# Row groups regrouped across four quarters of the matrix, with x kept resident as the residual, two-row interleaved transposes, and stores issued once per pair of groups

A Trainium2 kernel in raw Bass, reviewed for correctness before it was run.

## The reference

~~~python
import numpy as np
import jax
import jax.numpy as jnp
def _softmax(x, axis=-1):
    return jax.nn.softmax(x, axis=axis)
def _gelu(x):
    return jax.nn.gelu(x, approximate=True)
def _silu(x):
    return jax.nn.silu(x)
def _sigmoid(x):
    return jax.nn.sigmoid(x)
def _layernorm(x, axis=-1, eps=1e-05):
    m = jnp.mean(x, axis=axis, keepdims=True)
    v = jnp.var(x, axis=axis, keepdims=True)
    return (x - m) / jnp.sqrt(v + eps)
def _scatter_add(tgt, idx, src, axis=0):
    return tgt.at[idx].add(src)
def _segment_sum(src, seg, n):
    return jax.ops.segment_sum(src, seg, n)
kernel_name = 'mk_adj_resnorm_d1_adj_r2_e74a3f'
def setup_inputs(seed: int=0):
    np.random.seed(seed)
    _w = jnp.asarray
    def _rec_inputs():
        import jax
        import jax.numpy as jnp
        _gk = jax.random.key(seed)
        x = -0.000929 + 1 * jax.random.normal(jax.random.fold_in(_gk, 1), (8192, 64), jnp.float32)
        _w = (1.0 + jnp.arange(8192, dtype=jnp.float32)) ** (-0.5)
        _w = _w / _w.mean()
        _pij = jnp.clip(0.000488281 * _w[:, None] * _w[None, :], 0.0, 1.0)
        _a = jax.random.uniform(jax.random.fold_in(_gk, 2), (8192, 8192)) < _pij
        _a = jnp.logical_or(_a, jnp.eye(8192, dtype=bool))
        _af = _a.astype(jnp.float32)
        _af = _af * jax.random.uniform(jax.random.fold_in(_gk, 3), (8192, 8192), jnp.float32, 0.05, 1)
        adj = _af
        return (x, adj)
    x, adj = _rec_inputs()
    def _L0_gnn_setup():
        import jax, jax.numpy as jnp
        import numpy as np
        P_DROP = 0.1
        key = jax.random.key(seed)
        k1, k2, k3 = jax.random.split(key, 3)
        N, D = (8192, 64)
        x = jax.random.normal(k1, (N, D), dtype=jnp.float32)
        adj = jax.random.uniform(k2, (N, N), dtype=jnp.float32)
        u = jax.random.uniform(k3, (N, D), dtype=jnp.float32)
        return {'x': x, 'adj': adj, 'u': u}
    _L0_gnn_all = _L0_gnn_setup()
    _L0_gnn_in = {k: v for k, v in _L0_gnn_all.items() if k in ('u',)}
    del _L0_gnn_all
    return {'x': x, 'adj': adj, 'L0_gnn_u': _L0_gnn_in['u']}
def reference(x, adj, L0_gnn_u):
    import jax
    import jax.numpy as jnp
    def _L0_gnn_ref(x, adj, u):
        import jax, jax.numpy as jnp
        import numpy as np
        P_DROP = 0.1
        keep = (u >= P_DROP).astype(x.dtype)
        x_drop = x * keep / (1.0 - P_DROP)
        return jnp.matmul(adj, x_drop)
    x = _layernorm(x + _L0_gnn_ref(x, adj, L0_gnn_u), axis=-1)
    return x
_drawn_inputs = setup_inputs
def setup_inputs(seed=0):
    import zlib
    import numpy as np
    out = dict(_drawn_inputs(seed))
    spreads = {}
    factors = {}
    for name, (base, spread) in spreads.items():
        noise = np.random.default_rng([zlib.crc32(name.encode()), seed]).standard_normal(out[name].shape)
        drawn = base * np.exp(spread * noise) if base else spread * noise
        out[name] = jnp.asarray(drawn.astype(out[name].dtype))
    for name, factor in factors.items():
        out[name] = (out[name] * factor).astype(out[name].dtype)
    return out
~~~

## The kernel before

This version passed the check below.

~~~python
from contextlib import ExitStack
import concourse.bass as bass
from concourse import mybir
F32 = mybir.dt.float32
ALU = mybir.AluOpType
P = 128
Q = 4
B = 32
P_DROP = 0.1
EPS = 1e-5
def build(nc, x, adj, u, out):
    N, D = x.shape
    ROWS = 512
    G = N // ROWS
    KQ = N // Q
    KC = 512
    C = KQ // KC
    J = KC // B
    TH = ROWS // B // 2
    UNITS = 2 * C
    RING = 4
    W = ROWS // P
    LOADED = 16 * Q
    assert G % 2 == 0 and UNITS % RING == 0 and C % 2 == 0 and 2 * D == P
    adj_v = adj.rearrange("(g t r) (q k) -> g q r t k", g=G, r=B, q=Q)
    x_v = x.rearrange("(q k s) d -> q s k d", q=Q, s=B)
    u_v = u.rearrange("(q k s) d -> q s k d", q=Q, s=B)
    x_rows = x.rearrange("(g p w) d -> g p (w d)", g=G, w=W)
    out_rows = out.rearrange("(g p w) d -> g p (w d)", g=G, w=W)
    with ExitStack() as ctx:
        def sb(name, shape):
            return ctx.enter_context(nc.sbuf_tensor(name, shape, F32))
        def psum(name, shape):
            return ctx.enter_context(nc.psum_tensor(name, shape, F32))
        def sem(name):
            return ctx.enter_context(nc.semaphore(name))
        adj_in = sb("adj_in", [P, RING, TH * KC])
        adj_t = sb("adj_t", [P, 2, J * ROWS])
        x_drop = sb("x_drop", [P, C * J, D])
        u_sb = sb("u_sb", [P, C * J, D])
        fold = sb("fold", [P, D])
        sums = sb("sums", [P, ROWS])
        x_res = sb("x_res", [P, 2, W * D])
        h = sb("h", [P, 2, W * D])
        stats = sb("stats", [P, W, 6])
        mean_var = sb("mean_var", [P, 2, W, 2])
        var_eps = sb("var_eps", [P, 2, W])
        neg_half = sb("neg_half", [P, W])
        rstd = sb("rstd", [P, W])
        y = sb("y", [P, 2, W * D])
        acc = [psum(f"acc{i}", [P, 512]) for i in range(2)]
        agg = psum("agg", [P, 512])
        adj_loaded = [sem(f"adj_loaded{i}") for i in range(RING)]
        x_loaded = sem("x_loaded")
        x_dropped = sem("x_dropped")
        unit_turned = sem("unit_turned")
        chunk_used = sem("chunk_used")
        sums_copied = sem("sums_copied")
        agg_ready = sem("agg_ready")
        res_loaded = [sem(f"res_loaded{i}") for i in range(2)]
        h_ready = sem("h_ready")
        stats_ready = sem("stats_ready")
        stats_aggregated = sem("stats_aggregated")
        var_ready = sem("var_ready")
        rstd_ready = sem("rstd_ready")
        centred = sem("centred")
        h_free = sem("h_free")
        out_stored = [sem(f"out_stored{i}") for i in range(2)]
        fold_step = sem("fold_step")
        const_ready = sem("const_ready")
        def load_units(eng, quads, g, units, first):
            for n in units:
                if not first or n >= RING:
                    eng.wait_ge(unit_turned, g * UNITS + n - RING + 1)
                c, half = n // 2, n % 2
                for q in quads:
                    dst = adj_in[q * B:(q + 1) * B, n % RING, :].rearrange("p (t k) -> p t k", t=TH)
                    src = adj_v[g, q, :, half * TH:(half + 1) * TH, c * KC:(c + 1) * KC]
                    eng.dma_start(dst, src).then_inc(adj_loaded[n % RING], 16)
        def load_stream(eng, quads):
            load_units(eng, quads, 0, range(2), True)
            for q in quads:
                eng.dma_start(x_drop[q * B:(q + 1) * B, :, :], x_v[q]).then_inc(x_loaded, 16)
                eng.dma_start(u_sb[q * B:(q + 1) * B, :, :], u_v[q]).then_inc(x_loaded, 16)
            load_units(eng, quads, 0, range(2, UNITS), True)
            with eng.Fori(1, G) as g:
                load_units(eng, quads, g, range(UNITS), False)
        block = ctx.enter_context(nc.Block())
        @block.sync
        def _(sp):
            load_stream(sp, (0, 1))
        @block.scalar
        def _(act):
            load_stream(act, (2, 3))
        @block.vector
        def _(dve):
            def turn_units(g, units, first):
                for n in units:
                    c, half = n // 2, n % 2
                    dve.wait_ge(adj_loaded[n % RING], (g * (UNITS // RING) + n // RING + 1) * LOADED)
                    if half == 0 and (not first or c >= 2):
                        dve.wait_ge(chunk_used, g * C + c - 1)
                    src = adj_in[:, n % RING, :].rearrange("p (t j r) -> p t j r", t=TH, j=J)
                    dst = adj_t[:, c % 2, :].rearrange("p (j t r) -> p t j r", j=J, r=B)
                    nc.vector.transpose(dst[:, half * TH:(half + 1) * TH], src).then_inc(unit_turned, 1)
            def copy_sums(g, b):
                dve.wait_ge(chunk_used, (g + 1) * C)
                nc.vector.tensor_copy(sums[:, :], acc[b][:, :]).then_inc(sums_copied, 1)
            def add_residual(g, b):
                dve.wait_ge(agg_ready, g + 1)
                dve.wait_ge(res_loaded[b], (g - b) * 8 + 16)
                dve.wait_ge(h_free, g + 1)
                nc.vector.scalar_tensor_tensor(out=h[:, b, :], in0=agg[:, 0:W * D], scalar=1.0 / (1.0 - P_DROP),
                                               in1=x_res[:, b, :], op0=ALU.mult, op1=ALU.add).then_inc(h_ready, 1)
            def row_stats(b):
                for w in range(W):
                    nc.vector.bn_stats(out=stats[:, w, :], in_=h[:, b, w * D:(w + 1) * D]).then_inc(stats_ready, 1)
            def aggregate_stats(b):
                for w in range(W):
                    nc.vector.bn_aggr(out=mean_var[:, b, w, :], in_=stats[:, w, :]).then_inc(stats_aggregated, 1)
            def add_eps(b):
                nc.vector.tensor_scalar(var_eps[:, b, :], mean_var[:, b, :, 1], EPS, None, ALU.add).then_inc(var_ready, 1)
            def group(g, b):
                turn_units(g, range(0, 2), False)
                copy_sums(g - 1, 1 - b)
                turn_units(g, range(2, 4), False)
                add_residual(g - 1, 1 - b)
                dve.wait_ge(h_ready, g)
                turn_units(g, range(4, 5), False)
                row_stats(1 - b)
                dve.wait_ge(stats_ready, g * W)
                turn_units(g, range(5, 6), False)
                aggregate_stats(1 - b)
                dve.wait_ge(stats_aggregated, g * W)
                turn_units(g, range(6, 7), False)
                add_eps(1 - b)
                turn_units(g, range(7, UNITS), False)
            turn_units(0, range(2), True)
            dve.wait_ge(x_loaded, 2 * Q * 16)
            for c in range(C):
                steps = slice(c * J, (c + 1) * J)
                nc.vector.scalar_tensor_tensor(out=x_drop[:, steps, :], in0=u_sb[:, steps, :], scalar=P_DROP,
                                               in1=x_drop[:, steps, :], op0=ALU.is_ge,
                                               op1=ALU.mult).then_inc(x_dropped, 1)
            turn_units(0, range(2, UNITS), True)
            group(1, 1)
            with dve.Fori(1, G // 2) as pair:
                group(2 * pair, 0)
                group(2 * pair + 1, 1)
            copy_sums(G - 1, 1)
            add_residual(G - 1, 1)
            dve.wait_ge(h_ready, G)
            row_stats(1)
            dve.wait_ge(stats_ready, G * W)
            aggregate_stats(1)
            dve.wait_ge(stats_aggregated, G * W)
            add_eps(1)
        @block.tensor
        def _(pe):
            def contract(g, b, chunks, first=False, bank_used=True):
                for c in chunks:
                    pe.wait_ge(unit_turned, g * UNITS + 2 * c + 2)
                    if first:
                        pe.wait_ge(x_dropped, c + 1)
                    if c == 0 and bank_used:
                        pe.wait_ge(sums_copied, g - 1)
                    for j in range(J):
                        half = j % 2
                        last = nc.tensor.matmul(acc[b][half * D:(half + 1) * D, :], x_drop[:, c * J + j, :],
                                                adj_t[:, c % 2, j * ROWS:(j + 1) * ROWS],
                                                start=(c == 0 and j < 2), stop=(c == C - 1 and j >= J - 2))
                    last.then_inc(chunk_used, 1)
            def fold_halves(g):
                pe.wait_ge(sums_copied, g + 1)
                for w in range(W):
                    last = nc.tensor.matmul(agg[:, w * D:(w + 1) * D],
                                            sums[:, :].rearrange("k (p w) -> k w p", w=W)[:, w, :], fold[:, :],
                                            start=True, stop=True)
                last.then_inc(agg_ready, 1)
            def group(g, b):
                contract(g, b, range(0, 1))
                fold_halves(g - 1)
                contract(g, b, range(1, C))
            contract(0, 0, range(C), first=True, bank_used=False)
            contract(1, 1, range(0, 1), bank_used=False)
            pe.wait_ge(const_ready, 1)
            fold_halves(0)
            contract(1, 1, range(1, C))
            with pe.Fori(1, G // 2) as pair:
                group(2 * pair, 0)
                group(2 * pair + 1, 1)
            fold_halves(G - 1)
        @block.gpsimd
        def _(pool):
            def load_residual(g, b, first):
                if not first:
                    pool.wait_ge(h_ready, g - 1)
                pool.dma_start(x_res[:, b, :], x_rows[g]).then_inc(res_loaded[b], 16)
            def normalise(g, b, first):
                pool.wait_ge(var_ready, g + 1)
                nc.gpsimd.tensor_tensor(rstd[:, :], var_eps[:, b, :], neg_half[:, :], ALU.pow).then_inc(rstd_ready, 1)
                if not first:
                    pool.wait_ge(out_stored[b], (g - b) * 8)
                y_rows = y[:, b, :].rearrange("p (w d) -> p w d", w=W)
                nc.gpsimd.tensor_tensor(y_rows, h[:, b, :].rearrange("p (w d) -> p w d", w=W),
                                        mean_var[:, b, :, 0:1].broadcast_to([P, W, D]),
                                        ALU.subtract).then_inc(centred, 1)
                pool.wait_ge(rstd_ready, g + 1)
                pool.wait_ge(centred, g + 1)
                last = nc.gpsimd.tensor_tensor(y_rows, y_rows, rstd[:, :].rearrange("p (w d) -> p w d", d=1).broadcast_to([P, W, D]),
                                               ALU.mult)
                last.then_inc(h_free, 1)
                pool.wait_ge(h_free, g + 3)
                pool.dma_start(out_rows[g], y[:, b, :]).then_inc(out_stored[b], 16)
            pool.sem_inc(h_free, 2)
            load_residual(0, 0, True)
            load_residual(1, 1, True)
            nc.gpsimd.memset(fold[:, :], 0.0).then_inc(fold_step, 1)
            nc.gpsimd.memset(neg_half[:, :], -0.5).then_inc(fold_step, 1)
            pool.wait_ge(fold_step, 2)
            nc.gpsimd.affine_select(out=fold[:, :], in_=fold[:, :], compare_op=ALU.not_equal, fill=1.0, base=0,
                                    pattern=[[-1, D]], channel_multiplier=1).then_inc(fold_step, 1)
            pool.wait_ge(fold_step, 3)
            nc.gpsimd.affine_select(out=fold[:, :], in_=fold[:, :], compare_op=ALU.not_equal, fill=1.0, base=-D,
                                    pattern=[[-1, D]], channel_multiplier=1).then_inc(const_ready, 1)
            for b in range(2):
                normalise(b, b, True)
                load_residual(b + 2, b, False)
            with pool.Fori(1, G // 2 - 1) as pair:
                for b in range(2):
                    normalise(2 * pair + b, b, False)
                    load_residual(2 * pair + b + 2, b, False)
            for b in range(2):
                normalise(G - 2 + b, b, False)
            for b in range(2):
                pool.wait_ge(out_stored[b], G // 2 * 16)
def kernel(x, adj, L0_gnn_u):
    import numpy as np
    import concourse.bacc as bacc
    from concourse.bass_utils import run_bass_kernel_spmd
    nc = bacc.Bacc("TRN2", target_bir_lowering=False, num_devices=1)
    arrays, args = {}, []
    for name, a in (("x", x), ("adj", adj), ("u", L0_gnn_u)):
        a = np.ascontiguousarray(a)
        arrays[name] = a
        args.append(nc.dram_tensor(name, a.shape, mybir.dt.from_np(a.dtype), kind="ExternalInput").ap())
    out = nc.dram_tensor("out", x.shape, F32, kind="ExternalOutput").ap()
    build(nc, *args, out)
    r = run_bass_kernel_spmd(nc, [arrays], core_ids=[0])
    return r.results[0]["out"]
~~~

## The change

The rewrite builds each group of 512 output rows from four 128-row slices, one per quarter of the matrix. The rows of a group then land on the same partitions that already hold them in the resident copy of x. The residual is read straight from `x_sb`, so the per-group residual loads disappear. Loads of x and u and stores of the result move two adjacent rows per descriptor, and one set of four stores serves two groups. The adjacency ring becomes eight smaller slots, each turned by two stride-2 block transposes.

~~~diff
--- before.py
+++ after.py
@@ -9,39 +9,40 @@
 P_DROP = 0.1
 EPS = 1e-5
 def build(nc, x, adj, u, out):
     N, D = x.shape
-    ROWS = 512
-    G = N // ROWS
+    G = 16
+    ROWS = N // G
+    RP = ROWS // Q
+    TB = RP // B
     KQ = N // Q
     KC = 512
     C = KQ // KC
     J = KC // B
-    TH = ROWS // B // 2
-    UNITS = 2 * C
-    RING = 4
+    E = 2
+    UNITS = C * Q
+    RING = 8
     W = ROWS // P
     LOADED = 16 * Q
-    assert G % 2 == 0 and UNITS % RING == 0 and C % 2 == 0 and 2 * D == P
-    adj_v = adj.rearrange("(g t r) (q k) -> g q r t k", g=G, r=B, q=Q)
-    x_v = x.rearrange("(q k s) d -> q s k d", q=Q, s=B)
-    u_v = u.rearrange("(q k s) d -> q s k d", q=Q, s=B)
-    x_rows = x.rearrange("(g p w) d -> g p (w d)", g=G, w=W)
-    out_rows = out.rearrange("(g p w) d -> g p (w d)", g=G, w=W)
+    assert ROWS == 512 and G % 2 == 0 and UNITS % RING == 0 and C % 2 == 0 and 2 * D == P and W == TB
+    adj_v = adj.rearrange("(a g t r) (q k) -> g a q r t k", a=Q, t=TB, r=B, q=Q)
+    x_v = x.rearrange("(q k s e) d -> q s k (e d)", q=Q, s=B, e=E)
+    u_v = u.rearrange("(q k s e) d -> q s k (e d)", q=Q, s=B, e=E)
+    out_v = out.rearrange("(q k s e) d -> q s k (e d)", q=Q, s=B, e=E)
+    STEPS = C * J
     with ExitStack() as ctx:
         def sb(name, shape):
             return ctx.enter_context(nc.sbuf_tensor(name, shape, F32))
         def psum(name, shape):
             return ctx.enter_context(nc.psum_tensor(name, shape, F32))
         def sem(name):
             return ctx.enter_context(nc.semaphore(name))
-        adj_in = sb("adj_in", [P, RING, TH * KC])
+        adj_in = sb("adj_in", [P, RING, TB * KC])
         adj_t = sb("adj_t", [P, 2, J * ROWS])
-        x_drop = sb("x_drop", [P, C * J, D])
-        u_sb = sb("u_sb", [P, C * J, D])
+        x_sb = sb("x_sb", [P, STEPS * D])
+        x_drop = sb("x_drop", [P, STEPS * D])
         fold = sb("fold", [P, D])
         sums = sb("sums", [P, ROWS])
-        x_res = sb("x_res", [P, 2, W * D])
         h = sb("h", [P, 2, W * D])
         stats = sb("stats", [P, W, 6])
         mean_var = sb("mean_var", [P, 2, W, 2])
         var_eps = sb("var_eps", [P, 2, W])
@@ -56,36 +57,35 @@
         unit_turned = sem("unit_turned")
         chunk_used = sem("chunk_used")
         sums_copied = sem("sums_copied")
         agg_ready = sem("agg_ready")
-        res_loaded = [sem(f"res_loaded{i}") for i in range(2)]
         h_ready = sem("h_ready")
         stats_ready = sem("stats_ready")
         stats_aggregated = sem("stats_aggregated")
         var_ready = sem("var_ready")
         rstd_ready = sem("rstd_ready")
         centred = sem("centred")
         h_free = sem("h_free")
-        out_stored = [sem(f"out_stored{i}") for i in range(2)]
+        out_stored = sem("out_stored")
         fold_step = sem("fold_step")
         const_ready = sem("const_ready")
-        def load_units(eng, quads, g, units, first):
+        def load_units(eng, quads, g, units, ring_used):
             for n in units:
-                if not first or n >= RING:
+                if ring_used or n >= RING:
                     eng.wait_ge(unit_turned, g * UNITS + n - RING + 1)
-                c, half = n // 2, n % 2
+                c, a = n // Q, n % Q
                 for q in quads:
-                    dst = adj_in[q * B:(q + 1) * B, n % RING, :].rearrange("p (t k) -> p t k", t=TH)
-                    src = adj_v[g, q, :, half * TH:(half + 1) * TH, c * KC:(c + 1) * KC]
+                    dst = adj_in[q * B:(q + 1) * B, n % RING, :].rearrange("p (t k) -> p t k", t=TB)
+                    src = adj_v[g, a, q, :, :, c * KC:(c + 1) * KC]
                     eng.dma_start(dst, src).then_inc(adj_loaded[n % RING], 16)
         def load_stream(eng, quads):
-            load_units(eng, quads, 0, range(2), True)
             for q in quads:
-                eng.dma_start(x_drop[q * B:(q + 1) * B, :, :], x_v[q]).then_inc(x_loaded, 16)
-                eng.dma_start(u_sb[q * B:(q + 1) * B, :, :], u_v[q]).then_inc(x_loaded, 16)
-            load_units(eng, quads, 0, range(2, UNITS), True)
+                part = slice(q * B, (q + 1) * B)
+                eng.dma_start(x_sb[part, :].rearrange("p (k f) -> p k f", f=E * D), x_v[q]).then_inc(x_loaded, 16)
+                eng.dma_start(x_drop[part, :].rearrange("p (k f) -> p k f", f=E * D), u_v[q]).then_inc(x_loaded, 16)
+            load_units(eng, quads, 0, range(UNITS), False)
             with eng.Fori(1, G) as g:
-                load_units(eng, quads, g, range(UNITS), False)
+                load_units(eng, quads, g, range(UNITS), True)
         block = ctx.enter_context(nc.Block())
         @block.sync
         def _(sp):
             load_stream(sp, (0, 1))
@@ -93,26 +93,32 @@
         def _(act):
             load_stream(act, (2, 3))
         @block.vector
         def _(dve):
-            def turn_units(g, units, first):
+            def turn_units(g, units, buffers_used=True):
                 for n in units:
-                    c, half = n // 2, n % 2
+                    c, a = n // Q, n % Q
                     dve.wait_ge(adj_loaded[n % RING], (g * (UNITS // RING) + n // RING + 1) * LOADED)
-                    if half == 0 and (not first or c >= 2):
+                    if a == 0 and (buffers_used or c >= 2):
                         dve.wait_ge(chunk_used, g * C + c - 1)
-                    src = adj_in[:, n % RING, :].rearrange("p (t j r) -> p t j r", t=TH, j=J)
-                    dst = adj_t[:, c % 2, :].rearrange("p (j t r) -> p t j r", j=J, r=B)
-                    nc.vector.transpose(dst[:, half * TH:(half + 1) * TH], src).then_inc(unit_turned, 1)
+                    src = adj_in[:, n % RING, :].rearrange("p (t k s e) -> p e t k s", t=TB, s=B, e=E)
+                    dst = adj_t[:, c % 2, :].rearrange("p (k e a t r) -> p a e t k r", e=E, a=Q, t=TB, r=B)[:, a]
+                    for e in range(E):
+                        last = nc.vector.transpose(dst[:, e], src[:, e])
+                    last.then_inc(unit_turned, 1)
             def copy_sums(g, b):
                 dve.wait_ge(chunk_used, (g + 1) * C)
-                nc.vector.tensor_copy(sums[:, :], acc[b][:, :]).then_inc(sums_copied, 1)
+                src = acc[b][:, :].rearrange("f (q k s e) -> f e q k s", q=Q, s=B, e=E)
+                dst = sums[:, :].rearrange("f (k e q s) -> f e q k s", q=Q, s=B, e=E)
+                for e in range(E):
+                    last = nc.vector.tensor_copy(dst[:, e], src[:, e])
+                last.then_inc(sums_copied, 1)
             def add_residual(g, b):
                 dve.wait_ge(agg_ready, g + 1)
-                dve.wait_ge(res_loaded[b], (g - b) * 8 + 16)
                 dve.wait_ge(h_free, g + 1)
                 nc.vector.scalar_tensor_tensor(out=h[:, b, :], in0=agg[:, 0:W * D], scalar=1.0 / (1.0 - P_DROP),
-                                               in1=x_res[:, b, :], op0=ALU.mult, op1=ALU.add).then_inc(h_ready, 1)
+                                               in1=x_sb[:, bass.ds(g * (W * D), W * D)], op0=ALU.mult,
+                                               op1=ALU.add).then_inc(h_ready, 1)
             def row_stats(b):
                 for w in range(W):
                     nc.vector.bn_stats(out=stats[:, w, :], in_=h[:, b, w * D:(w + 1) * D]).then_inc(stats_ready, 1)
             def aggregate_stats(b):
@@ -120,30 +126,28 @@
                     nc.vector.bn_aggr(out=mean_var[:, b, w, :], in_=stats[:, w, :]).then_inc(stats_aggregated, 1)
             def add_eps(b):
                 nc.vector.tensor_scalar(var_eps[:, b, :], mean_var[:, b, :, 1], EPS, None, ALU.add).then_inc(var_ready, 1)
             def group(g, b):
-                turn_units(g, range(0, 2), False)
+                turn_units(g, range(0, 4))
                 copy_sums(g - 1, 1 - b)
-                turn_units(g, range(2, 4), False)
+                turn_units(g, range(4, 8))
                 add_residual(g - 1, 1 - b)
                 dve.wait_ge(h_ready, g)
-                turn_units(g, range(4, 5), False)
+                turn_units(g, range(8, 9))
                 row_stats(1 - b)
                 dve.wait_ge(stats_ready, g * W)
-                turn_units(g, range(5, 6), False)
+                turn_units(g, range(9, 10))
                 aggregate_stats(1 - b)
                 dve.wait_ge(stats_aggregated, g * W)
-                turn_units(g, range(6, 7), False)
+                turn_units(g, range(10, 11))
                 add_eps(1 - b)
-                turn_units(g, range(7, UNITS), False)
-            turn_units(0, range(2), True)
+                turn_units(g, range(11, UNITS))
             dve.wait_ge(x_loaded, 2 * Q * 16)
             for c in range(C):
-                steps = slice(c * J, (c + 1) * J)
-                nc.vector.scalar_tensor_tensor(out=x_drop[:, steps, :], in0=u_sb[:, steps, :], scalar=P_DROP,
-                                               in1=x_drop[:, steps, :], op0=ALU.is_ge,
-                                               op1=ALU.mult).then_inc(x_dropped, 1)
-            turn_units(0, range(2, UNITS), True)
+                steps = slice(c * J * D, (c + 1) * J * D)
+                nc.vector.scalar_tensor_tensor(out=x_drop[:, steps], in0=x_drop[:, steps], scalar=P_DROP,
+                                               in1=x_sb[:, steps], op0=ALU.is_ge, op1=ALU.mult).then_inc(x_dropped, 1)
+            turn_units(0, range(UNITS), buffers_used=False)
             group(1, 1)
             with dve.Fori(1, G // 2) as pair:
                 group(2 * pair, 0)
                 group(2 * pair + 1, 1)
@@ -158,24 +162,24 @@
         @block.tensor
         def _(pe):
             def contract(g, b, chunks, first=False, bank_used=True):
                 for c in chunks:
-                    pe.wait_ge(unit_turned, g * UNITS + 2 * c + 2)
+                    pe.wait_ge(unit_turned, g * UNITS + (c + 1) * Q)
                     if first:
                         pe.wait_ge(x_dropped, c + 1)
                     if c == 0 and bank_used:
                         pe.wait_ge(sums_copied, g - 1)
                     for j in range(J):
                         half = j % 2
-                        last = nc.tensor.matmul(acc[b][half * D:(half + 1) * D, :], x_drop[:, c * J + j, :],
+                        i = c * J + j
+                        last = nc.tensor.matmul(acc[b][half * D:(half + 1) * D, :], x_drop[:, i * D:(i + 1) * D],
                                                 adj_t[:, c % 2, j * ROWS:(j + 1) * ROWS],
                                                 start=(c == 0 and j < 2), stop=(c == C - 1 and j >= J - 2))
                     last.then_inc(chunk_used, 1)
             def fold_halves(g):
                 pe.wait_ge(sums_copied, g + 1)
                 for w in range(W):
-                    last = nc.tensor.matmul(agg[:, w * D:(w + 1) * D],
-                                            sums[:, :].rearrange("k (p w) -> k w p", w=W)[:, w, :], fold[:, :],
+                    last = nc.tensor.matmul(agg[:, w * D:(w + 1) * D], sums[:, w * P:(w + 1) * P], fold[:, :],
                                             start=True, stop=True)
                 last.then_inc(agg_ready, 1)
             def group(g, b):
                 contract(g, b, range(0, 1))
@@ -191,31 +195,27 @@
                 group(2 * pair + 1, 1)
             fold_halves(G - 1)
         @block.gpsimd
         def _(pool):
-            def load_residual(g, b, first):
-                if not first:
-                    pool.wait_ge(h_ready, g - 1)
-                pool.dma_start(x_res[:, b, :], x_rows[g]).then_inc(res_loaded[b], 16)
-            def normalise(g, b, first):
+            def normalise(g, b):
                 pool.wait_ge(var_ready, g + 1)
                 nc.gpsimd.tensor_tensor(rstd[:, :], var_eps[:, b, :], neg_half[:, :], ALU.pow).then_inc(rstd_ready, 1)
-                if not first:
-                    pool.wait_ge(out_stored[b], (g - b) * 8)
-                y_rows = y[:, b, :].rearrange("p (w d) -> p w d", w=W)
-                nc.gpsimd.tensor_tensor(y_rows, h[:, b, :].rearrange("p (w d) -> p w d", w=W),
-                                        mean_var[:, b, :, 0:1].broadcast_to([P, W, D]),
+                h_rows = h[:, b, :].rearrange("p (w d) -> p w d", w=W)
+                nc.gpsimd.tensor_tensor(h_rows, h_rows, mean_var[:, b, :, 0:1].broadcast_to([P, W, D]),
                                         ALU.subtract).then_inc(centred, 1)
                 pool.wait_ge(rstd_ready, g + 1)
                 pool.wait_ge(centred, g + 1)
-                last = nc.gpsimd.tensor_tensor(y_rows, y_rows, rstd[:, :].rearrange("p (w d) -> p w d", d=1).broadcast_to([P, W, D]),
-                                               ALU.mult)
-                last.then_inc(h_free, 1)
-                pool.wait_ge(h_free, g + 3)
-                pool.dma_start(out_rows[g], y[:, b, :]).then_inc(out_stored[b], 16)
+                nc.gpsimd.tensor_tensor(y[:, b, :].rearrange("p (w d) -> p w d", w=W), h_rows,
+                                        rstd[:, :].rearrange("p (w d) -> p w d", d=1).broadcast_to([P, W, D]),
+                                        ALU.mult).then_inc(h_free, 1)
+            def store(pair):
+                pool.wait_ge(h_free, 2 * pair + 4)
+                blocks = 2 * W // E
+                for q in range(Q):
+                    pool.dma_start(out_v[q, :, bass.ds(pair * blocks, blocks), :],
+                                   y[q * B:(q + 1) * B, :, :].rearrange("p b (k f) -> p (b k) f", f=E * D)
+                                   ).then_inc(out_stored, 16)
             pool.sem_inc(h_free, 2)
-            load_residual(0, 0, True)
-            load_residual(1, 1, True)
             nc.gpsimd.memset(fold[:, :], 0.0).then_inc(fold_step, 1)
             nc.gpsimd.memset(neg_half[:, :], -0.5).then_inc(fold_step, 1)
             pool.wait_ge(fold_step, 2)
             nc.gpsimd.affine_select(out=fold[:, :], in_=fold[:, :], compare_op=ALU.not_equal, fill=1.0, base=0,
@@ -223,18 +223,16 @@
             pool.wait_ge(fold_step, 3)
             nc.gpsimd.affine_select(out=fold[:, :], in_=fold[:, :], compare_op=ALU.not_equal, fill=1.0, base=-D,
                                     pattern=[[-1, D]], channel_multiplier=1).then_inc(const_ready, 1)
             for b in range(2):
-                normalise(b, b, True)
-                load_residual(b + 2, b, False)
-            with pool.Fori(1, G // 2 - 1) as pair:
+                normalise(b, b)
+            store(0)
+            with pool.Fori(1, G // 2) as pair:
+                pool.wait_ge(out_stored, pair * Q * 16)
                 for b in range(2):
-                    normalise(2 * pair + b, b, False)
-                    load_residual(2 * pair + b + 2, b, False)
-            for b in range(2):
-                normalise(G - 2 + b, b, False)
-            for b in range(2):
-                pool.wait_ge(out_stored[b], G // 2 * 16)
+                    normalise(2 * pair + b, b)
+                store(pair)
+            pool.wait_ge(out_stored, G // 2 * Q * 16)
 def kernel(x, adj, L0_gnn_u):
     import numpy as np
     import concourse.bacc as bacc
     from concourse.bass_utils import run_bass_kernel_spmd
~~~

## The check

The check is the build for the chip, then a run in the instruction-level simulator with its race detector on. The run must end, and the outputs must be finite and agree with the reference within bounds. The ways it can end:

A. it passes
B. a data race: two accesses to the same memory (SBUF, PSUM or DRAM) that nothing orders, a PSUM bank conflict among them
C. a semaphore race: a wait that different increments can meet, or an increment or clear that is not ordered with a wait and can change what the wait sees
D. deadlock or hang: instructions wait on each other for ever, whether the build finds the cycle, the simulator stops, or the run times out
E. NaN or inf turns up in an output or on the way
F. wrong values: finite, but they differ from the reference by more than the check allows
G. a read of memory that was never written or still holds another tile's data, or an access out of bounds
H. the build refuses the kernel: no space, an operand or instruction that the hardware rules do not allow, or a check of the builder such as low-precision accumulation
I. the chip stops the program with an error

## The review, before the run

Constants: G=16, ROWS=512, TB=4, KC=512, C=4, J=16, UNITS=16, RING=8, W=4, LOADED=64.

**Contraction layout.** Safe.
- `x_v` puts row q·2048+k·64+2s+e at partition 32q+s, step 2k+e.
- The transposes read column c·512+k·64+2s+e and write `(k e a t r)`, so j=2k+e. Step c·16+j names the same row of x.
- Source and destination views are both [P,4,8,32], and 8·2·4·4·32=8192 fills one `adj_t` buffer.

**Output layout.** Safe.
- `copy_sums` reads column q·128+k·64+2s+e and writes k·256+e·128+32q+s. `sums[:, w*P:(w+1)*P]` with w=2k+e therefore has column 32q+s.
- That matches `x_sb` at offset g·256+w·64. The largest read ends at 15·256+256=4096, the tensor's width.
- `store` writes k blocks 4·pair to 4·pair+3, and `p (b k) f` has one uniform stride of 128. Eight pairs cover all 32 blocks.

**Adjacency ring.** Safe.
- A reload waits for `unit_turned` ≥ 16g+n−7, which is exactly the count after the slot's previous unit.
- Each fill adds 4·16=64, and the wait is (2g+n//8+1)·64. The next fill cannot start before that wait has passed and the unit has been turned.
- Only the second transpose increments. The earlier version already relied on ordered VectorE completions at intermediate counts (`unit_turned`, `x_dropped`), so the second completion covers the first.

**`adj_t`, PSUM and `sums`.** Safe.
- Buffer reuse waits for `chunk_used` ≥ 4g+c−1, and PE waits for 16g+4(c+1) turned units.
- `acc[b]` is rewritten only after `sums_copied` ≥ g−1. The three accumulators are full-bank tensors.
- `agg` and `sums` for g are rewritten only after `add_residual(g-1)` has waited for `agg_ready`, and the DVE has then waited for `h_ready`.

**x and u.** Eight loads give 128, matching `2 * Q * 16`. The in-place mask is elementwise, and PE waits for `x_dropped`. Nothing writes `x_sb` later.

**Deadlock.** Safe. x loads are issued before the ring. PE can run chunk 0, then the fold after `copy_sums`, then chunk 1, whose units are turned before the DVE waits for `agg_ready`.

**`h`, `y` and stores.** Safe.
- `h` is now centred in place by Pool. The statistics reads precede it through `stats_ready`, `stats_aggregated` and `var_ready`.
- `add_residual(g)` waits for `h_free` ≥ g+1, which means normalise(g−2) is done, given the initial 2.
- `store(pair)` waits for 2·pair+4, so both multiplies are done. `y` is reused after `out_stored` ≥ 64·pair, and the final wait is 512=8·64.

**Space and build.** The large tensors take about 160 KiB per partition and the rest a few more, under the roughly 208 KiB usable. The new build risks are the VectorE operand `bass.ds(g * (W * D), W * D)` and the stride-2 transpose source. Both look legal.

**Least trusted place: `rstd`.**
- It is one buffer. Previously `pool.wait_ge(h_free, g + 3)` followed every multiply. Now that wait stands only in `store`.
- Between b=0 and b=1, the second `pow` overwrites `rstd` while the first multiply, which reads it, has not been waited for.
- `var_ready` ≥ g+2 does not help. It implies only `h_free` ≥ g+2, which is normalise(g−1). Across pairs, the wait in `store` does order it.
- This is a write after a read on one engine, over the same partitions. The Trainium skill's "GPSIMD Engine Reference" says a core starts the next instruction after finishing its own share, and each core owns its partitions. The old values are therefore read first.
- The hazard documented for Pool is reading what another core wrote, which does not occur here. A detector that demands a semaphore even for this case would report it.

**Numerics.** Scale, mask, eps and variance are unchanged; only the grouping of fp32 sums differs.

Chances: A 0.61, B 0.26, C 0.03, D 0.02, E 0.01, F 0.02, G 0.01, H 0.04, I 0.00.

Forecast: A

## The result

The version failed with a data race.

~~~text
RaceCondition: Single-core race (core 0)
WRITE(rstd) without proper synchronization with prior op READ(rstd) which is Pool instruction #12, but this WRITE is only synchronized with Pool instructions through #11.
Prior Instruction I-1272 :  PL TensorTensor wait:S[centred]>=1 out=[dt.float32@y_set:[[512, 128], [1, 256]]] in=[dt.float32@h_set:[[512, 128], [1, 256]], dt.float32@rstd_set:[[4, 128], [1, 4], [0, 64]]] op=AluOpType.mult  update:S[h_free]++1
Current Instruction I-1274 :  PL TensorTensor wait:S[var_ready]>=2 out=[dt.float32@rstd_set:[[4, 128], [1, 4]]] in=[dt.float32@var_eps_set+4:[[8, 128], [1, 4]], dt.float32@neg_half_set:[[4, 128], [1, 4]]] op=AluOpType.pow  update:S[rstd_ready]++1
~~~

## The repair

A later version passed the same check. Against the failing version:

~~~diff
--- before.py
+++ after.py
@@ -47,7 +47,7 @@
         mean_var = sb("mean_var", [P, 2, W, 2])
         var_eps = sb("var_eps", [P, 2, W])
         neg_half = sb("neg_half", [P, W])
-        rstd = sb("rstd", [P, W])
+        rstd = sb("rstd", [P, 2, W])
         y = sb("y", [P, 2, W * D])
         acc = [psum(f"acc{i}", [P, 512]) for i in range(2)]
         agg = psum("agg", [P, 512])
@@ -198,14 +198,14 @@
         def _(pool):
             def normalise(g, b):
                 pool.wait_ge(var_ready, g + 1)
-                nc.gpsimd.tensor_tensor(rstd[:, :], var_eps[:, b, :], neg_half[:, :], ALU.pow).then_inc(rstd_ready, 1)
+                nc.gpsimd.tensor_tensor(rstd[:, b, :], var_eps[:, b, :], neg_half[:, :], ALU.pow).then_inc(rstd_ready, 1)
                 h_rows = h[:, b, :].rearrange("p (w d) -> p w d", w=W)
                 nc.gpsimd.tensor_tensor(h_rows, h_rows, mean_var[:, b, :, 0:1].broadcast_to([P, W, D]),
                                         ALU.subtract).then_inc(centred, 1)
                 pool.wait_ge(rstd_ready, g + 1)
                 pool.wait_ge(centred, g + 1)
                 nc.gpsimd.tensor_tensor(y[:, b, :].rearrange("p (w d) -> p w d", w=W), h_rows,
-                                        rstd[:, :].rearrange("p (w d) -> p w d", d=1).broadcast_to([P, W, D]),
+                                        rstd[:, b, :].rearrange("p (w d) -> p w d", d=1).broadcast_to([P, W, D]),
                                         ALU.mult).then_inc(h_free, 1)
             def store(pair):
                 pool.wait_ge(h_free, 2 * pair + 4)
~~~

## Which parts matter

Each of these was run through the same check:

- only the part of the repair at lines 50 to 50 (from `rstd = sb("rstd", [P, W])`) of the failing version: was refused by the build ("AssertionError: tensor_tensor free size mismatch: AP[0] has 8 elements per partition, AP[1] has 4 elements per partition /   line 246, in kernel: build(nc, *args, out) /   line 197, in build: @block.gpsimd")
- only the part of the repair at lines 201 to 201 (from `nc.gpsimd.tensor_tensor(rstd[:, :], var_eps[:, b, :], neg_half[:, :], `) of the failing version: was refused by the build ("IndexError: too many indices for AP: access pattern is 2-dimensional, but 3 were indexed /   line 246, in kernel: build(nc, *args, out) /   line 197, in build: @block.gpsimd")
- only the part of the repair at lines 208 to 208 (from `rstd[:, :].rearrange("p (w d) -> p w d", d=1).broadcast_to([P, W, D]),`) of the failing version: was refused by the build ("IndexError: too many indices for AP: access pattern is 2-dimensional, but 3 were indexed /   line 246, in kernel: build(nc, *args, out) /   line 197, in build: @block.gpsimd")
- the repair without its part at lines 50 to 50 (from `rstd = sb("rstd", [P, W])`) of the failing version: was refused by the build ("IndexError: too many indices for AP: access pattern is 2-dimensional, but 3 were indexed /   line 246, in kernel: build(nc, *args, out) /   line 197, in build: @block.gpsimd")
- the repair without its part at lines 201 to 201 (from `nc.gpsimd.tensor_tensor(rstd[:, :], var_eps[:, b, :], neg_half[:, :], `) of the failing version: was refused by the build ("AssertionError: tensor_tensor free size mismatch: AP[0] has 8 elements per partition, AP[1] has 4 elements per partition /   line 246, in kernel: build(nc, *args, out) /   line 197, in build: @block.gpsimd")
- the repair without its part at lines 208 to 208 (from `rstd[:, :].rearrange("p (w d) -> p w d", d=1).broadcast_to([P, W, D]),`) of the failing version: was refused by the build ("ValueError: Input dims and shape must have the same length. input_dims = [["p"], ["w", "d"]], input_shape = [128, 2, 4] /   line 246, in kernel: build(nc, *args, out) /   line 197, in build: @block.gpsimd")

## Why

**The fault.** `rstd = sb("rstd", [P, W])` is one buffer shared by every group. `normalise` writes it with `nc.gpsimd.tensor_tensor(rstd[:, :], ... ALU.pow)` and reads it last in the multiply that ends in `.then_inc(h_free, 1)`.

In the passing version every `normalise` had `pool.wait_ge(h_free, g + 3)` between its multiply and its store. The semaphore starts at 2 through `pool.sem_inc(h_free, 2)`, so g+3 means that g+1 multiplies are complete, that of group g included. The wait stood before the store, but it also ordered the next `pow` behind that multiply.

The change moved the store out of `normalise` into `store(pair)`, once per pair. Its wait is `pool.wait_ge(h_free, 2 * pair + 4)`. Between the two calls in `for b in range(2):` nothing on Pool now waits for the first multiply.

**How the message comes about.** The prior instruction waits for `centred` ≥ 1, so it is the multiply of `normalise(0, 0)`. The current one waits for `var_ready` ≥ 2, which is g+1 with g=1, so it is the `pow` of `normalise(1, 1)`.

The latest waits on Pool's own results before that `pow` were `rstd_ready` ≥ 1 and `centred` ≥ 1. Both are raised by instructions ahead of the multiply. This agrees with "only synchronized with Pool instructions through #11" while the multiply is #12.

The path through VectorE does not help. `var_ready` ≥ 2 follows `add_residual(1)`, which waits for `h_free` ≥ 2. The initial `sem_inc` alone meets that. In general `var_ready` ≥ g+2 guarantees only the multiplies up to that of group g−1. The same pair of instructions stands in every trip of `pool.Fori(1, G // 2)`, though the tool stopped at the first pair, which stands before that loop.

**The repair.** It makes `rstd` `[P, 2, W]` and indexes it by `b` in the write and the read.
- The `pow` of b=1 now writes other bytes than the multiply of b=0 reads.
- Slot b is used again two groups later. The first `pow` of the next pair comes after `store`, whose count of 2·pair+4 means that 2·pair+2 multiplies are complete, both of the pair included.

This is a cure: the unordered overlap no longer exists, and the remaining reuse has a wait. `y`, `h`, `mean_var` and `var_eps` already had a slot per `b` and are unchanged.

**What the part runs decide.** All six partial versions were refused by the build for shape or index mismatches. The declaration, the write and the read are therefore one edit. These runs do not separate their effects on the race.

The rest of the change is not at fault: the row regrouping, the resident `x_sb`, the transposes and the paired stores stand unchanged in the repaired version, which passed.

Restoring `pool.wait_ge(h_free, g + 3)` at the end of `normalise` would also order the two (not run).

**Not settled.** No run shows whether the values of `rstd` would ever have come out wrong.

## On a chip

Probably only the checker objects. The Trainium skill's "GPSIMD Engine Reference" says that each core starts the next Pool instruction once it has finished its share of the last, and that core k keeps its own 16 partitions; here the read and the write of a partition fall to the same core. The hazard that page reports as measured is a read of what a different core wrote; a same-core overwrite is not reported there, and no chip run is shown.

## The review in hindsight

The review named the cause exactly: a single `rstd`, the lost wait `pool.wait_ge(h_free, g + 3)`, and the `pow` of b=1 against the multiply of b=0. It also worked out that `var_ready` does not cover it. It still forecast A at 0.61 and left B at 0.26.

What went wrong is the use made of "The old values are therefore read first." That is an argument about the chip, which no run contradicts, and it was used to answer a question about a race detector. The last sentence of the next point, "A detector that demands a semaphore even for this case would report it", left the deciding point as a mere possibility.

The code gave evidence for the stricter reading. Pool waits on its own results over the same partitions in `pool.wait_ge(fold_step, 2)`, `pool.wait_ge(rstd_ready, g + 1)` and `pool.wait_ge(centred, g + 1)`. VectorE's own reuse of `stats` is covered by `dve.wait_ge(stats_aggregated, g * W)`. In the passing version the overwrite of `rstd` was covered too. Nothing there showed an uncovered overwrite after a read on one engine being accepted. With the overlap proved and no wait found, B should have led.

## What to carry to other kernels

When a wait moves out of a loop body or is batched, list every buffer that it ordered, not only the transfer that it stood in front of; here a wait placed for a store also protected a scratch buffer.
If neighbouring buffers have a slot per parity, check whether each scratch buffer beside them has one too, and which wait stands before the next write to the same bytes.
Treat an overwrite by one GPSIMD compute instruction of what an earlier one reads as needing a wait that covers the read, or an explicit drain, under this race detector, even where each core touches only its own partitions.
Take a semaphore's initial increments off its count before saying which instruction a wait covers.
